# A change to a kernel

A Trainium2 kernel in raw Bass. Each change is traced through the code before it is run; then its result is given, and at the end why.

## The inputs

The reference program's inputs, by name, type and shape:

~~~text
L0_attn_x: float32 [8, 256, 128]
L0_attn_wq_sem: float32 [128, 64]
L0_attn_wk_sem: float32 [128, 64]
L0_attn_wq_geo: float32 [128, 64]
L0_attn_wk_geo: float32 [128, 64]
L0_attn_wv: float32 [128, 128]
L0_attn_wo: float32 [128, 128]
L0_attn_k_sem_null: float32 [64]
L0_attn_k_geo_null: float32 [64]
L0_attn_v_null: float32 [128]
L0_ffn_attn_norm_w: float32 [128]
L0_ffn_ffn_norm_w: float32 [128]
L0_ffn_qkv_w: float32 [128, 1536]
L0_ffn_qkv_b: float32 [1536]
L0_ffn_proj_w: float32 [1024, 128]
L0_ffn_proj_b: float32 [128]
L0_ffn_attn_sink: float32 [16]
L0_ffn_gate_w: float32 [128, 32]
L0_ffn_gate_b: float32 [32]
L0_ffn_W_up: float32 [32, 128, 256]
L0_ffn_W_down: float32 [32, 128, 128]
~~~

## The kernel

This version passes the check below. Parts that the changes do not touch are left out, as marked.

~~~python
import math
from contextlib import ExitStack
import numpy as np
import concourse.bass as bass
from concourse import mybir
ACT = mybir.ActivationFunctionType
ALU = mybir.AluOpType
AX = mybir.AxisListType
F32 = mybir.dt.float32
F32R = mybir.dt.float32r
BF16 = mybir.dt.bfloat16
U32 = mybir.dt.uint32
I32 = mybir.dt.int32
BATCH, T, D = 8, 256, 128
P = 128
TILES = BATCH * T // P
TOKENS = BATCH * T
H = 16
G = 4
KV, DH = 4, 64
QB = H * DH // P
KB = KV * DH // P
HD = 4
VD = 8
E, TOPK, DFF = 32, 4, 128
WINDOW = 128
EPS = 1e-5
# ... lines 28 to 31 left out
REGION = TOKENS
# ... lines 33 to 37 left out
PITCH = REGION + P
XROWS = E * PITCH + P
ROW = D + 8
R_W, R_ID = D, D + 1
# ... lines 42 to 46 left out
W_QK, W_V = 0, (QB + KB) * P
W_SKIP = (QB + KB) * P
W_PROJ = W_V + KV * DH
W_GATE = W_PROJ + QB * D
W_END = W_GATE + E
M_Q, M_QS, M_K, M_KS, M_V, M_O, M_END = (P * i for i in range(7))
C_B, C_BS, C_W1, C_W2, C_NULL, C_END = 0, QB + KB, 2 * (QB + KB), 2 * (QB + KB) + 1, 2 * (QB + KB) + 2, 2 * (QB + KB) + 3
R_BV = 0
R_PB = R_BV + KV * DH
R_SINK = R_PB + D
R_GB = R_SINK + H
R_VN = R_GB + E
R_END = R_VN + P
T_FFN, T_MID = 0, 4 * T
T_ID = 8 * T
T_HEAD = T_ID + P
# ... lines 63 to 65 left out
T_ANSWER = T_ROW + NBLOCKS
T_SPARE = T_ANSWER + TILES * TOPK
T_IOTA16 = T_SPARE + 1
T_ORIGIN = T_IOTA16 + TILES
T_ONE = T_ORIGIN + 1
T_END = T_ONE + P
# ... lines 72 to 76 left out
B_END = B_BASE + E
def shape_constants():
# ... lines 79 to 87 left out
    ffn = rotary(angle, DH ** -0.5, -sign) + rotary(angle, 1.0, -sign)
# ... lines 89 to 99 left out
    answer = (part + P * np.arange(TILES, dtype=f32)[None, :])[:, :, None] * TOPK + np.arange(TOPK, dtype=f32)
    answer = answer.reshape(P, TILES * TOPK)
    sixteen = np.tile(np.arange(TILES, dtype=f32) * P, (P, 1))
    table = np.concatenate(ffn + mid + [np.eye(P, dtype=f32), head, iota, blocks, first_row, answer,
                                        ANSWERS + part, sixteen, -PITCH * part - P,
# ... lines 105 to 108 left out
    before = (query < key).astype(f32)
    masks = [np.eye(P)] + [future] * 4 + [stale, future] * 2 + [before, (query <= key).astype(f32), np.ones((P, P))]
    expert = np.arange(E)[None, :]
    masks += [np.where(query < P // 2, expert * (2 * REGION // P), 2 * (expert + 1))]
# ... lines 113 to 119 stand in the diff
               OVERLAP - 5: [("step", 2)], OVERLAP - 4: [("step", 3), ("added", 0)],
               OVERLAP - 3: [("step", 4), ("added", 1)], OVERLAP - 2: [("step", 5), ("added", 2), ("stat", 1)],
               OVERLAP - 1: [("step", 6), ("step", 7), ("added", 3), ("norm", 1), ("ahead", 0)],
               OVERLAP: [("added", 4)]}
class Signals:
    def __init__(self, sems, past):
        self.sems, self.past = sems, past
    def __getitem__(self, name):
        return self.sems[name]
    def at(self, name, value):
        return self.sems[name], value + self.past[name]
# ... lines 131 to 142 left out
def primed(name):
    return int(name in PRIMED)
# ... lines 145 to 156 left out
class Frame:
    def __init__(self, now, steps, weigh):
        self.now, self.steps, self.weigh = now, steps, weigh
# ... lines 160 to 164 left out
class Board:
    def __init__(self):
        self.now, self.until, self.last = 0.0, [0.0] * SIDE, [None] * SIDE
    def frame(self, f):
        self.now = max(self.now + SCORES_US, FRAME_US * f)
    def take(self, kind, freed):
        bank = min(range(SIDE), key=lambda b: (self.until[b], b))
        takes, read_after = HOLD_US[kind]
        self.now = max(self.now, self.until[bank]) + takes
        self.until[bank] = self.now + read_after
# ... lines 175 to 181 stand in the diff
        self.values = KV * DH if ffn else P
        self.lag = lag = 1 if ffn else 2
        rope = [("rope", i) for i in range(self.ropes)]
        value = [("value", 0), ("value", 1)]
        self.front = [("turn_x", 0)] + (rope + value if ffn else
                                        rope + value + [("null", 0), ("null", 1)])
        at = [-1, 0, 1, 2, 3, 4, 5, 6] if ffn else [4, 5, 5, 6, 6, 7, 7]
        self.halves = 2 if ffn else 1
        self.slots = UNITS + (15 if ffn else 5)
        steps = [[] for _ in range(self.slots)]
        for lt in range(4):
            for half in range(self.halves):
                steps[4 * lt + (6 if ffn else 7)].append((0, "spread", self.halves * lt + half))
            steps[4 * lt + 8].append((0, "project", lt))
            if ffn:
                steps[4 * lt + 10].append((0, "turn_h", lt))
                steps[4 * lt + 11].append((0, "gate", lt))
                steps[4 * lt + 14].append((0, "place", lt))
        fronts = {}
# ... lines 201 to 206 stand in the diff
        self.turned, self.result = {}, {}
        self.ahead = [step for k, (b, *step) in fronts.pop(-1, [])]
    def piece(self, what, n):
        if what in ("step", "ahead"):
            kind, arg = (self.front if what == "step" else self.ahead)[n]
            self.side.append(self.bank_for(kind, self.freed_by(0, what == "ahead", kind, arg)))
    def frames(self):
        return UNITS * (ROUNDS - 1) + self.slots
    def frame(self, f):
        ffn, lag, fronts, steps, n = self.ffn, self.lag, self.fronts, self.steps, len(self.side)
        now = [(k, f - UNITS * k) for k in range(ROUNDS) if 0 <= f - UNITS * k < self.slots]
        todo = fronts.get(f, []) + [(k, step) for k, s in now for step in steps[s]]
# ... lines 219 to 222 left out
        for k, step in todo[0:1]:
# ... lines 224 to 238 left out
        for k, step in todo[1:]:
# ... lines 240 to 243 left out
    def step(self, frame, k, step, n):
        ahead, kind, arg = step
# ... lines 246 to 270 left out
def build(nc, x, table, masks, ffn_w, mid_w, columns, rows, w_up, w_down, out):
    routed = nc.dram_tensor("routed", (XROWS, ROW), F32).ap()
    by_half = nc.dram_tensor("by_half", (P, D), F32).ap()
    null_by_half = nc.dram_tensor("null_by_half", (P, 1), F32).ap()
    answers = nc.dram_tensor("answers", (ANSWERS, D), F32).ap()
    by_block = nc.dram_tensor("by_block", (NBLOCKS * P, D), F32).ap()
    with ExitStack() as ctx:
        def sb(name, shape, dt=F32):
            return ctx.enter_context(nc.sbuf_tensor(name, shape, dt))
        def sem(name):
            return ctx.enter_context(nc.semaphore(name))
        ps = ctx.enter_context(nc.psum_tensor("ps", [P, 8, 512], F32))
        BANK_SIDE = 4
        BANK_UP, BANK_XT, BANK_HT, BANK_Y = 0, 4, 5, 6
        xr = sb("xr", [P, TILES * D])
        tb = sb("tb", [P, T_END])
        mk = sb("mk", [P, B_END], BF16)
        wf = sb("wf", [P, W_END])
        wm = sb("wm", [P, M_END])
        col = sb("col", [P, C_END])
        row = sb("row", [P, R_END])
        ident = tb[:, T_ID:T_ID + P]
        head_mask = tb[:, T_HEAD:T_HEAD + H]
        iota = tb[:, T_IOTA:T_IOTA + E]
        neg_sink = sb("neg_sink", [P, H])
        bias_col = sb("bias_col", [P, QB + KB])
        null_q = sb("null_q", [P, H])
        nothing = sb("nothing", [P, ROW])
        stat = sb("stat", [P, 2, 6])
# ... lines 300 to 302 left out
        minus_half = sb("minus_half", [P, 4])
        eps = sb("eps", [P, 1])
# ... lines 305 to 307 left out
        xT = sb("xT", [P, T])
# ... lines 309 to 332 left out
        null_v = sb("null_v", [P, 1])
# ... lines 334 to 350 left out
        minus_one = sb("minus_one", [P, 1])
        pairs = sb("pairs", [P, 2, E])
        picked = sb("picked", [P, E], BF16)
        earlier = sb("earlier", [P, E], BF16)
# ... lines 355 to 370 left out
        spot = sb("spot", [P, TILES * TOPK], U32)
# ... lines 372 to 375 left out
        vz = shared[:, 2 * H * T:2 * H * T + 4 * H * 32].rearrange("p (s c h w) -> p s c h w", s=2, c=2, h=H)
# ... lines 377 to 380 left out
        last_answers = shared[:, 0:TILES * TOPK * D].rearrange("p (t r) -> p t r", t=TILES)
        queries = qT[:, :, :, :].rearrange("p a b c -> p (a b c)")
        rows_in = queries[:, 0:XSLOTS * GROUP * ROW].rearrange("p (s g d) -> p s g d", s=XSLOTS, g=GROUP)
        probs = prob[:, :, :, :].rearrange("p a b c -> p (a b c)")
# ... lines 385 to 390 stand in the diff
        cleared = sem("cleared")
        permuted = sem("permuted")
        pads_zero = sem("pads_zero")
        padded = sem("padded")
        tail_fetched = [sem(f"tail_fetched{b}") for b in range(BATCH)]
        tail_step = sem("tail_step")
        prep = sem("prep")
        stored = sem("stored")
        mid_sems = {s: sem(f"mid_{s}") for s, n in ATTENTION_SIGNALS.items() if n[1]}
# ... lines 400 to 406 stand in the diff
        def walk(first, mid, last):
            for what in FFN_START:
# ... lines 409 to 414 stand in the diff
            for f in range(max(layers[1].frames(), OVERLAP + layers[2].frames())):
                if f < layers[1].frames():
                    mid(1, f)
                for what in EARLY_START.get(f, ()):
                    last(0, *what)
                if f >= OVERLAP:
                    last(1, f - OVERLAP)
            yield 1
# ... lines 423 to 429 stand in the diff
        def mid_signals(L):
            return layers[1].signals if L is layers[2] else None
        def side_of(L, use):
            return ps[:, BANK_SIDE + L.side[use][0], :]
        def take(L, steps, front_step, tail_step):
            for k, (ahead, kind, arg), use in steps:
                misc = side_of(L, use)
                if ahead:
                    front_step(2 * k + ahead, ahead % 2, misc, use, kind, arg)
                else:
                    tail_step(k, misc, use, kind, arg)
        def front(L, front_step, what, n):
            if what in ("step", "ahead"):
                b = int(what == "ahead")
# ... lines 444 to 471 left out
        def later(b):
            return b > 0
        def sent(number, slot, turns):
            return (f"y_sent{slot}", 16 * GROUP * turns) if number else (f"stored{slot}", 16 * turns)
        def keys(lt):
            return P * (lt % 2 + 1)
        def by_head(cols):
            return cols.rearrange("p (g h) -> p g h", g=G)
# ... lines 480 to 484 left out
        @block.sync
        def _(sp):
            tokens = x.rearrange("b (t p) d -> p (b t) d", p=P)
# ... lines 488 to 519 stand in the diff
                    r = L.ropes * b + i
                    sp.wait_ge(*S.at("sine_ready", r + 1))
                    for n in range(2):
                        sp.dma_start(swapped[n:P:2, r % RING, :], rot_b[1 - n:P:2, r % RING, :])\
                            .then_inc(S[f"swapped{r % RING}"], 16)
                def load_experts(e, down):
                    W = moe[layers.index(L) // 2]
                    two = slice(e, e + 2)
                    if down:
                        sp.dma_start(by_expert[:, two, 2 * DFF:EW], w_down[two].rearrange("e f d -> f e d"))\
                            .then_inc(W["w_loaded"], 16)
                    else:
                        sp.dma_start(by_expert[:, two, 0:2 * DFF], w_up[two].rearrange("e d f -> d e f"))\
                            .then_inc(W["w_loaded"], 16)
                def run(whole, *what):
# ... lines 535 to 540 stand in the diff
                        swap_pairs(b, i)
                    if L.ffn and 8 <= f < 8 + E:
                        if f == 8 and L is layers[2]:
                            sp.wait_ge(*mid_signals(L).at("y_full", 2 * BATCH))
                        load_experts((f - 8) // 2 * 2, f % 2)
                return run
            def experts(number):
                S = moe[number]
                L = layers[2 * number]
                sp.wait_ge(pads_zero, 16)
                sp.wait_ge(*S.at("plan_step", 4))
                for n in range(4):
                    sp.wait_ge(*L.signals.at(f"sent{n}", BATCH * 32))
                def row_offsets(g):
                    _, values = nc.values_load_multi_w_load_instructions(
                        block_rows[0:1, GROUP * g:GROUP * (g + 1)], engines=(mybir.EngineType.SP,), min_val=0,
                        max_val=XROWS - P)
                    return values
                for g in range(NGROUPS):
                    rows = row_offsets(g)
                    if g >= XSLOTS:
                        old = g - XSLOTS
                        sp.wait_ge(*S.at(*sent(number, old % YSLOTS, old // YSLOTS + 1)))
                    for b, at in enumerate(rows):
                        sp.dma_start(rows_in[:, g % XSLOTS, b, :], routed[bass.ds(at, P), :])\
# ... lines 566 to 572 stand in the diff
                    .then_inc(tail_fetched[b], 16)
            for b in range(BATCH):
                sp.wait_ge(tail_step, 4 * (b + 1))
                sp.dma_start(out[b].rearrange("(t p) d -> p t d", p=P),
                             xr[:, b * T:(b + 1) * T].rearrange("p (t d) -> p t d", d=D)).then_inc(stored, 16)
# ... lines 578 to 585 stand in the diff
                    if L.side[use][1]:
                        owner, name, value = L.side[use][1]
                        pe.wait_ge(*owner.at(name, value))
                def front_step(b, par, misc, use, kind, i):
                    side_free(use)
                    if kind == "turn_x":
                        pe.wait_ge(*S.at("normed", 2 * b + 2))
                        for t in range(2):
# ... lines 594 to 599 stand in the diff
                        else:
                            pair = ((wm[:, M_K:], wm[:, M_KS:]), (wm[:, M_Q:], wm[:, M_QS:]))[i]
                        for n, w in enumerate(pair):
                            last = pe.matmul(misc[:, n * T:(n + 1) * T], w[:, 0:P], xT[:, :], start=True, stop=True)
                    elif kind == "value":
                        if not later(b) and L is layers[0]:
                            pe.wait_ge(loaded_second, 16 * LOADS[1])
                        w = wf[:, W_V:W_V + KV * DH] if L.ffn else wm[:, M_V:M_V + P]
                        last = pe.matmul(misc[:, 0:L.values], xT[:, i * P:(i + 1) * P], w, start=True, stop=True)
                    elif kind == "null":
                        pe.wait_ge(*S.at("q_ready", b + 1))
                        last = pe.matmul(misc[:, 0:H], mid_q[:, par, i * P:(i + 1) * P], null_q[:, :],
# ... lines 612 to 649 left out
                def ffn_scores(k, s, half):
# ... lines 651 to 653 left out
                    if half == 0:
# ... lines 655 to 659 left out
                        for side in range(2):
                            to = ps[:, bank + side, :].rearrange("p (h k) -> p h k", h=2)[:, :, 0:keys(lt)]
# ... lines 662 to 664 left out
                    pe.wait_ge(*S.at("q_ready", G * b + g + 1))
                    pe.wait_ge(*S.at("k_ready", b + 1))
                    for n in range(2):
                        for side in range(2):
                            rows = slice(DH * side, DH * side + DH)
# ... lines 670 to 673 left out
                def mid_scores(k, s, half):
                    b, j, lt, g = 2 * k + s // 8, s // 8, s // 4, s % 4
                    if half == 0:
# ... lines 677 to 679 left out
                        pe.wait_ge(*S.at("k_ready", G * b + g + 1))
# ... lines 681 to 686 left out
                    if behind:
                        to = ps[:, bank + n, :]
                    else:
# ... lines 690 to 692 left out
                        to = ps[:, bank, 256 * n:256 * n + 256]
                    to = to.rearrange("p (h k) -> p h k", h=2)
# ... lines 695 to 712 left out
                def weigh(k, s, use):
                    b, j, lt, g = 2 * k + s // 8, s // 8, s // 4, s % 4
                    pe.wait_ge(*S.at("pT_ready", UNITS * k + s + 1))
                    if lt % 2:
                        pe.wait_ge(*S.at("pT1_ready", G * b + g + 1))
# ... lines 718 to 739 left out
                        last.then_inc(S["y_full"], 1)
                def run(whole, *what):
                    if not whole:
# ... lines 743 to 748 stand in the diff
                    take(L, frame.steps[0:1], front_step, tail_step)
                    if frame.unit(0):
                        scores(k, s, 1)
# ... lines 752 to 760 left out
            def experts(number):
# ... lines 762 to 764 left out
                pe.wait_ge(*L.signals.at("pick_ready", TILES))
                pe.wait_ge(*L.signals.at("picked", TILES - 1))
                pe.wait_ge(*L.signals.at("place_step", 3 * TILES))
# ... lines 768 to 793 left out
                def ups(g, at):
# ... lines 795 to 797 left out
                    for b in range(GROUP):
                        to = ps[:, BANK_UP + 2 * (g % 2) + b // 2, 256 * (b % 2):256 * (b % 2) + 256]
# ... lines 800 to 834 left out
        @block.vector
        def _(dve):
            for sems in (ffn_sems, mid_sems):
# ... lines 838 to 865 stand in the diff
                    for t in range(2):
                        xt = xr[:, b * T + t * P:b * T + t * P + P]
                        dve.bn_stats(stat[:, t, :], xt).then_inc(S["stats"], 1)
                def moments(b):
                    for t in range(2):
                        dve.bn_aggr(mv[:, t, :], stat[:, t, :]).then_inc(S["moments"], 1)
                    dve.wait_ge(*S.at("moments", 2 * b + 2))
                    dve.tensor_scalar(powers[:, 0, :], mv[:, :, 1], EPS, None, ALU.add).then_inc(S["pow_ready"], 1)
                    if L.ffn:
                        dve.tensor_scalar(powers[:, 1, :], mv[:, :, 1], 1.0 + EPS, EPS * EPS, ALU.mult, ALU.add)\
                            .then_inc(S["pow_ready"], 1)
                def norm(b):
# ... lines 878 to 884 left out
                    for t in range(2):
                        xt = xr[:, b * T + t * P:b * T + t * P + P]
                        dve.tensor_scalar(xn[:, t, :], xt, mv[:, t, 0:1], rstd[:, 0, t:t + 1], ALU.subtract,
                                          ALU.mult).then_inc(S["xn_ready" if L.ffn else "normed"], 1)
                    if L.ffn:
                        for t in range(2):
                            xt = xr[:, b * T + t * P:b * T + t * P + P]
                            dve.tensor_scalar(hh[:, t, :], xt, mv[:, t, 0:1], rstd[:, 1, t:t + 1], ALU.subtract,
                                              ALU.mult).then_inc(S["normed"], 1)
                def rotated(b, i, misc, to, angle, ready):
# ... lines 895 to 897 left out
                    elif later(b):
                        dve.wait_ge(*S.at("q_ready", G * (b - 1) + i + 1))
# ... lines 900 to 914 left out
                def front_step(b, par, misc, use, kind, i):
# ... lines 916 to 918 left out
                    elif kind == "rope":
# ... lines 920 to 922 left out
                        for n, to in enumerate((rot_a, rot_b)):
                            src, angle = misc[:, n * T:(n + 1) * T], tb[:, t0 + n * T:t0 + (n + 1) * T]
                            dve.tensor_tensor(to[:, i, 0:T], src, angle, ALU.mult).then_inc(S["rot_ready"], 1)
                    elif kind == "value":
# ... lines 927 to 932 left out
                        else:
                            if not later(b) and i == 0:
                                dve.wait_ge(*S.at("vz_zero", 1))
                            to = vz[:, par, i, :, :].rearrange("p (g h) (m d) -> p g h m d", g=G, d=VD)
# ... lines 937 to 980 left out
                def tail_step(k, misc, use, kind, arg):
# ... lines 982 to 992 left out
                    elif kind == "spread":
                        dve.wait_ge(*S.at("yraw_ready", tile + 1))
                        dve.scalar_tensor_tensor(nully[:, :], misc[:, P:2 * P], null_v[:, 0:1], yraw[:, lt % 2, 0:P],
                                                 ALU.mult, ALU.add).then_inc(S["null_step"], 1)
                        dve.wait_ge(*S.at("null_step", tile + 1))
                        dve.tensor_tensor(yT[:, 0:P], misc[:, 0:P], nully[:, :], ALU.mult).then_inc(S["yT_ready"], 1)
# ... lines 999 to 1003 left out
                    elif kind == "project":
                        dve.tensor_tensor(xt, misc[:, 0:D], xt, ALU.add).then_inc(S["x1_ready"], 1)
                    elif kind == "gate":
# ... lines 1007 to 1013 left out
                        dve.tensor_scalar(ntop[:, :], top8[:, 0:1], -1.0, None, ALU.mult).then_inc(S["top_shift"], 1)
# ... lines 1015 to 1023 left out
                    elif kind == "place":
# ... lines 1025 to 1027 left out
                        dve.tensor_tensor(ranks[:, :, :], picks[:, :, :], misc[:, 0:E].unsqueeze(1).broadcast_to(shape),
                                          ALU.mult).then_inc(S["place_step"], 1)
# ... lines 1030 to 1035 left out
                def combine(b, par):
                    dve.wait_ge(*S.at(f"fetched{par}", 128 * (b // 2 + 1)))
                    for n in range(TOPK):
# ... lines 1039 to 1041 left out
                        dve.tensor_tensor(xt, answer[:, par, :, n * D:(n + 1) * D], xt, ALU.add)\
                            .then_inc(S["combined"], 1)
                    dve.wait_ge(*S.at("combined", 4 * b + 4))
                    dve.sem_inc(S["settled"], 1)
                def start(what, n):
                    if what == "stat":
# ... lines 1048 to 1058 stand in the diff
                    if not whole:
# ... lines 1060 to 1068 stand in the diff
                    if not early:
                        take(L, frame.steps[0:1], front_step, tail_step)
                    if frame.unit(0):
                        k, s = frame.unit(0)
# ... lines 1073 to 1093 left out
            def experts(number):
# ... lines 1095 to 1107 left out
                dve.tensor_copy(nb[:, :], nb_one[:, 0:1].broadcast_to([E, P])).then_inc(S["nb_step"], 1)
# ... lines 1109 to 1122 left out
                dve.scalar_tensor_tensor(block_row[:, :], plan[:, 0, :], float(PITCH), tb[:, T_ROW:T_ROW + NBLOCKS],
                                         ALU.mult, ALU.add).then_inc(S["plan_step"], 1)
# ... lines 1125 to 1185 left out
                if number:
                    for b in range(BATCH):
                        dve.wait_ge(tail_fetched[b], 16)
                        xt = xr[:, b * T:(b + 1) * T].rearrange("p (t d) -> p t d", t=2)
                        for n in range(TOPK):
                            if n:
                                dve.wait_ge(tail_step, 4 * b + n)
                            dve.tensor_tensor(xt, last_answers[:, 2 * b:2 * b + 2, n * D:(n + 1) * D], xt, ALU.add)\
# ... lines 1194 to 1196 left out
        def _(act):
            act.dma_start(wf[:, QB * P:(QB + KB) * P], ffn_w[:, QB * P:(QB + KB) * P]).then_inc(loaded_first, 16)
            for c in (0, 8 * DH):
                for side in range(2):
# ... lines 1201 to 1211 stand in the diff
                    tile = 4 * k + lt
                    act.wait_ge(*S.at("rms_ready", tile + 1))
                    if later(k):
                        act.wait_ge(*S.at(f"sent{lt}", 64 * k))
                    act.activation(row_out[:, lt, :, 0:D], x1[:, :].unsqueeze(1).broadcast_to([P, TOPK, D]), ACT.Copy,
                                   scale=rms[:, 0:1]).then_inc(S["h2_ready"], 1)
                def front_step(b, par, misc, use, kind, i):
                    if kind == "turn_x":
                        act.wait_ge(*S.at("misc_full", use + 1))
                        if L.ffn:
                            act.activation(xT[:, :], misc[:, 0:T], ACT.Copy, scale=col[:, C_W1:C_W1 + 1])\
# ... lines 1223 to 1261 left out
                def tail_step(k, misc, use, kind, arg):
                    lt = arg
                    tile = 4 * k + lt
                    if kind == "project" and L.ffn:
                        act.wait_ge(*S.at("x1_ready", tile + 1))
                        act.activation(junk[:, :], x1[:, :], ACT.Square, scale=D ** -0.5, accum_out=msq[:, :])\
                            .then_inc(S["square_ready"], 1)
                    elif kind == "turn_h":
                        act.wait_ge(*S.at("misc_full", use + 1))
                        act.activation(h2T[:, :], misc[:, 0:P], ACT.Copy, scale=col[:, C_W2:C_W2 + 1])\
# ... lines 1272 to 1275 left out
                            .then_inc(S["top_exp"], 1)
                def run(whole, *what):
                    if not whole:
# ... lines 1279 to 1284 stand in the diff
                        use = frame.weigh
                        copy_y(k, s, use)
                    copies = frame.unit(L.lag) and frame.unit(L.lag)[1] // 4 % 2
# ... lines 1288 to 1303 left out
            def experts(number):
                S = moe[number]
                def copy_x(g):
# ... lines 1307 to 1309 left out
                    act.activation(eT[:, g % 2, :, :], ps[:, BANK_XT, :].rearrange("p (b d) -> p b d", b=GROUP),
                                   ACT.Copy, scale=col[:, C_W2:C_W2 + 1]).then_inc(S["xT_ready"], 1)
# ... lines 1312 to 1329 left out
                        silu(g + 1)
                    if not number and g >= 2:
                        store(g - 2)
# ... lines 1333 to 1341 stand in the diff
                    if kind == "rope" and not L.ffn:
                        pool.wait_ge(*S.at("rot_ready", 2 * (L.ropes * b + i) + 2))
                        if later(b):
# ... lines 1345 to 1351 left out
                def add_swapped(b, i):
                    r = L.ropes * b + i
                    pool.wait_ge(*S.at("cosine_ready", r + 1))
                    pool.wait_ge(*S.at(f"swapped{r % RING}", 32 * (r // RING + 1)))
                    if later(b):
                        pool.wait_ge(*S.at("scores_full", 8 * (b - 1)))
                    to = qT[:, b % 2, 2 * i - 2:2 * i, :] if i else keyT[:, b % 2, :, :]
                    pool.tensor_tensor(to.rearrange("p n t -> p (n t)"), rot_a[:, r % RING, :], swapped[:, r % RING, :], ALU.add)\
                        .then_inc(S["q_ready" if i else "k_ready"], 1)
                def residual_base(b, par):
# ... lines 1362 to 1367 stand in the diff
                def spread_keys(b, par, g):
                    pool.wait_ge(*S.at("kT_ready", b + 1))
                    shape = [P, 4, T]
                    pool.tensor_tensor(
                        kz[:, par, 4 * g:4 * g + 4, :], kT[:, :].unsqueeze(1).broadcast_to(shape),
                        head_mask[:, 4 * g:4 * g + 4].unsqueeze(2).broadcast_to(shape), ALU.mult)\
# ... lines 1374 to 1376 left out
                def root(b):
                    n = 2 if L.ffn else 1
                    pool.wait_ge(*S.at("pow_ready", n * b + n))
                    if later(b):
# ... lines 1381 to 1384 left out
                def rms_norm(k, lt):
                    tile = 4 * k + lt
                    pool.wait_ge(*S.at("square_ready", tile + 1))
                    pool.tensor_tensor(msq_eps[:, :], msq[:, :], eps[:, :], ALU.add).then_inc(S["rms_step"], 1)
# ... lines 1389 to 1392 left out
                def pick(k, lt):
                    tile = 4 * k + lt
                    step = 2 * tile
# ... lines 1396 to 1401 left out
                    pool.wait_ge(*S.at("pick_step", step + 2))
# ... lines 1403 to 1410 left out
                    pool.tensor_tensor(row_out[:, lt, :, R_W:R_W + 1].rearrange("p k w -> p (k w)"), etop[:, :],
                                       rsum[:, 0:1].broadcast_to([P, TOPK]), ALU.mult).then_inc(S["row_ready"], 1)
                def send(k, lt, n):
                    tile = 4 * k + lt
                    if n == 0:
# ... lines 1416 to 1419 left out
                        if tile < TILES - 1:
                            pool.tensor_tensor(earlier[:, :], earlier[:, :], picked[:, :], ALU.add).then_inc(S["picked"], 1)
# ... lines 1422 to 1453 left out
                def run(whole, *what):
# ... lines 1455 to 1458 left out
                    if f == 0 and L is layers[0]:
                        pool.wait_ge(loaded_second, 16 * LOADS[1])
# ... lines 1461 to 1504 left out
def kernel(**inputs):
# ... lines 1506 to 1516 left out
    ffn_w = np.concatenate([qkv[:, :nqk], partners(qkv[:, :nqk], 2, False), qkv[:, nqk:], proj, a["ffn_gate_w"]], axis=1)
# ... lines 1518 to 1520 left out
    mid_w = np.concatenate([joint("q", False), joint("q", True), joint("k", False), joint("k", True),
                            a["attn_wv"], a["attn_wo"]], axis=1)
    null = np.concatenate([a["attn_k_sem_null"], a["attn_k_geo_null"]])[:, None]
    columns = np.concatenate([bias[:nqk].reshape(-1, P).T, partners(bias[:nqk], 2, False).reshape(-1, P).T,
                              a["ffn_attn_norm_w"][:, None], a["ffn_ffn_norm_w"][:, None], null], axis=1)
    rows = np.concatenate([bias[nqk:], a["ffn_proj_b"], a["ffn_attn_sink"], a["ffn_gate_b"], a["attn_v_null"]])[None, :]
    table, masks = shape_constants()
# ... lines 1528 to 1539 left out
~~~

## The check

Each version is built for the chip and then run in the instruction-level simulator with its race detector on. The run must end, and the outputs must be finite and agree with the reference within bounds. A version can fail by a data race, a semaphore race, a deadlock, NaN or inf, wrong values, a read of memory that it has not written, or a refusal by the build. The simulator fills memory that was never written with NaN and refuses most reads of bytes that still belong to an earlier tile.

## Change 1, to the kernel above

~~~diff
--- before.py
+++ after.py
@@ -113,7 +113,8 @@
     return np.ascontiguousarray(table, dtype=f32), np.concatenate(masks, axis=1).astype(np.dtype("bfloat16"))
 FFN_STEPS, MID_STEPS = 1 + 1 + G + 2, 1 + 2 + 2 + 2
 FFN_START = [("stat", 0), ("norm", 0)] + [("step", n) for n in range(FFN_STEPS)] + \
-    [("added", n) for n in range(1 + G)] + [("stat", 1), ("norm", 1), ("ahead", 0)]
+    [("added", n) for n in range(1 + G)]
+SECOND_START = {0: [("stat", 1), ("norm", 1), ("ahead", 0)]}
 MID_START = [("stat", 0), ("norm", 0)] + [("step", n) for n in range(MID_STEPS)] + [("spread", 0)]
 OVERLAP = UNITS * ROUNDS
 EARLY_START = {OVERLAP - 8: [("stat", 0)], OVERLAP - 7: [("norm", 0)], OVERLAP - 6: [("step", 0), ("step", 1)],
@@ -175,7 +176,7 @@
         owner, self.last[bank] = self.last[bank], freed
         return bank, owner
 class Layer:
-    def __init__(self, ffn, signals, board, begin):
+    def __init__(self, ffn, signals, board, begin, alone=False):
         self.ffn, self.signals, self.board, self.begin = ffn, signals, board, begin
         self.ropes = 1 + G if ffn else 2
         self.width = DH if ffn else VD
@@ -201,6 +202,7 @@
         for b in range(1, BATCH):
             k = (b - 1) // 2
             for step, slot in zip(self.front, at):
+                slot += int(alone and b == 1 and step[0] == "rope")
                 fronts.setdefault(8 * (b - 1) + slot, []).append((k, (b - 2 * k,) + step))
         self.fronts, self.steps = fronts, steps
         self.plan, self.side = [], []
@@ -385,6 +387,9 @@
         eT, sg, eh, ehT = (probs[:, 1024 * n:1024 * (n + 1)].rearrange("p (s g d) -> p s g d", s=2, g=GROUP)
                            for n in range(4))
         ey = yraw[:, :, :].rearrange("p a b -> p (a b)").rearrange("p (s g d) -> p s g d", s=YSLOTS, g=GROUP)
+        loaded_rows = sem("loaded_rows")
+        loaded_ident = sem("loaded_ident")
+        constants = sem("constants")
         loaded_first = sem("loaded_first")
         loaded_second = sem("loaded_second")
         loaded_third = sem("loaded_third")
@@ -400,7 +405,7 @@
         ffn_sems = {s: sem(f"ffn_{s}") for s, n in ATTENTION_SIGNALS.items() if n[0]}
         expert_sems = {s: sem(f"expert_{s}") for s in EXPERT_SIGNALS}
         alone, shared_board = Board(), Board()
-        layers = [Layer(True, Signals(ffn_sems, {s: primed(s) for s in ffn_sems}), alone, 0),
+        layers = [Layer(True, Signals(ffn_sems, {s: primed(s) for s in ffn_sems}), alone, 0, True),
                   Layer(False, Signals(mid_sems, {s: primed(s) for s in mid_sems}), shared_board, 0),
                   Layer(True, Signals(ffn_sems, {s: primed(s) + int(BATCH * ATTENTION_SIGNALS[s][0])
                                                  for s in ffn_sems}), shared_board, OVERLAP)]
@@ -409,6 +414,8 @@
                 first(0, *what)
             for f in range(layers[0].frames()):
                 first(1, f)
+                for what in SECOND_START.get(f, ()):
+                    first(0, *what)
             yield 0
             for what in MID_START:
                 mid(0, *what)
@@ -423,7 +430,7 @@
         for n in walk(*([lambda frame, *what, L=L: L.frame(*what) if frame else L.piece(*what) for L in layers])):
             pass
         moe = [Signals(expert_sems, {s: 0 for s in expert_sems}), Signals(expert_sems, EXPERT_SIGNALS)]
-        LOADS = 10, 11, 5
+        LOADS = 7, 12, 5
         def program(eng, attention, experts):
             for n in walk(*[attention(L) for L in layers]):
                 experts(n)
@@ -488,32 +495,27 @@
             stream = xr[:, :].rearrange("p (c d) -> p c d", d=D)
             def load(to, source, group):
                 sp.dma_start(to, source).then_inc(group, 16)
-            load(stream[:, 0:4, :], tokens[:, 0:4, :], loaded_first)
-            load(tb[:, T_ID:T_END], table[:, T_ID:T_END], loaded_first)
-            load(col[:, :], columns, loaded_first)
+            load(stream[:, 0:2, :], tokens[:, 0:2, :], loaded_rows)
+            load(tb[:, T_ID:T_END], table[:, T_ID:T_END], loaded_ident)
+            load(col[:, :], columns, loaded_ident)
+            load(tb[:, T_FFN:T_MID], table[:, T_FFN:T_MID], loaded_first)
             load(row[:, :], rows.broadcast_to([P, R_END]), loaded_first)
-            load(tb[:, T_FFN:T_MID], table[:, T_FFN:T_MID], loaded_first)
             load(wf[:, W_V:W_PROJ], ffn_w[:, W_SKIP + W_V:W_SKIP + W_PROJ], loaded_second)
+            load(mk[:, :], masks, loaded_second)
+            load(stream[:, 2:4, :], tokens[:, 2:4, :], loaded_second)
             load(wf[:, W_GATE:W_END], ffn_w[:, W_SKIP + W_GATE:W_SKIP + W_END], loaded_second)
-            for h in range(4):
-                sp.dma_start(by_half.rearrange("(h g d) n -> h g d n", h=4, g=G)[h],
-                             mid_w[:, M_O:M_END].rearrange("(g h d) n -> h g d n", g=G, h=4)[h]).then_inc(permuted, 16)
-                sp.dma_start(null_by_half.rearrange("(h g d) n -> h g d n", h=4, g=G)[h],
-                             rows[0, R_VN:R_VN + P].rearrange("(g h d n) -> h g d n", g=G, h=4, n=1)[h]).then_inc(permuted, 16)
-            for c in (W_PROJ, W_PROJ + 4 * D):
-                for side in range(2):
-                    for n in range(2):
-                        load(wf[DH * side:DH * side + DH, c:c + 4 * D]
-                             .rearrange("p (b n d) -> p n b d", b=2, n=2)[:, n, :, :],
-                             ffn_w[DH * n:DH * n + DH, W_SKIP + c:W_SKIP + c + 4 * D]
-                             .rearrange("p (s b d) -> p s b d", s=2, b=2)[:, side, :, :], loaded_second)
-            load(mk[:, :], masks, loaded_second)
-            load(stream[:, 4:TILES, :], tokens[:, 4:TILES, :], loaded_third)
-            load(tb[:, T_MID:T_ID], table[:, T_MID:T_ID], loaded_third)
-            load(wm[:, 0:M_O], mid_w[:, 0:M_O], loaded_third)
-            sp.wait_ge(permuted, 128)
-            load(wm[:, M_O:M_END], by_half, loaded_third)
-            load(null_v[:, :], null_by_half, loaded_third)
+            def load_rest():
+                for h in range(4):
+                    sp.dma_start(by_half.rearrange("(h g d) n -> h g d n", h=4, g=G)[h],
+                                 mid_w[:, M_O:M_END].rearrange("(g h d) n -> h g d n", g=G, h=4)[h]).then_inc(permuted, 16)
+                    sp.dma_start(null_by_half.rearrange("(h g d) n -> h g d n", h=4, g=G)[h],
+                                 rows[0, R_VN:R_VN + P].rearrange("(g h d n) -> h g d n", g=G, h=4, n=1)[h]).then_inc(permuted, 16)
+                load(stream[:, 4:TILES, :], tokens[:, 4:TILES, :], loaded_third)
+                load(tb[:, T_MID:T_ID], table[:, T_MID:T_ID], loaded_third)
+                load(wm[:, 0:M_O], mid_w[:, 0:M_O], loaded_third)
+                sp.wait_ge(permuted, 128)
+                load(wm[:, M_O:M_END], by_half, loaded_third)
+                load(null_v[:, :], null_by_half, loaded_third)
             def attention(L):
                 S = L.signals
                 def swap_pairs(b, i):
@@ -535,6 +537,8 @@
                     if not whole:
                         if L.ffn and what[0] == "step" and L.front[what[1]][0] == "rope":
                             swap_pairs(0, L.front[what[1]][1])
+                            if L is layers[0] and L.front[what[1]][1] == L.ropes - 1:
+                                load_rest()
                         return
                     f, frame = what[0], L.plan[what[0]]
                     for b, i, use in ropes_of(L, frame.steps):
@@ -566,7 +570,6 @@
                             .then_inc(S[f"x_loaded{g % XSLOTS}"], 16)
                 for n in range(YSLOTS):
                     sp.wait_ge(*S.at(*sent(number, n, NGROUPS // YSLOTS)))
-            sp.wait_ge(cleared, 1)
             program(sp, attention, experts)
             for b in range(BATCH):
                 sp.dma_start(last_answers[:, 2 * b:2 * b + 2, :], answers.rearrange("(t p k) d -> p t (k d)", p=P, k=TOPK)[:, 2 * b:2 * b + 2, :])\
@@ -578,8 +581,7 @@
             sp.wait_ge(stored, 16 * BATCH)
         @block.tensor
         def _(pe):
-            pe.wait_ge(loaded_first, 16 * LOADS[0])
-            pe.wait_ge(prep, 11)
+            pe.wait_ge(loaded_ident, 32)
             def attention(L):
                 S = L.signals
                 def side_free(use):
@@ -594,6 +596,8 @@
                             last = pe.transpose(misc[:, t * P:(t + 1) * P], (hh if L.ffn else xn)[:, t, :], ident)
                     elif kind == "rope":
                         pe.wait_ge(*S.at("xT_ready", b + 1))
+                        if not later(b) and L is layers[0]:
+                            pe.wait_ge(loaded_first, 16 * LOADS[0])
                         if L.ffn:
                             at = W_QK + block_of(i) * P
                             pair = wf[:, at:], wf[:, at + P:]
@@ -743,6 +747,8 @@
                         front(L, front_step, *what)
                         return
                     frame = L.plan[what[0]]
+                    if what[0] == 0 and L is layers[0]:
+                        pe.wait_ge(prep, 9)
                     if frame.unit(0):
                         k, s = frame.unit(0)
                         scores(k, s, 0)
@@ -838,28 +844,29 @@
                 for name in PRIMED:
                     if name in sems:
                         dve.sem_inc(sems[name], 1)
+            dve.memset(eps[:, :], EPS).then_inc(constants, 1)
+            dve.memset(minus_one[:, :], -1.0).then_inc(constants, 1)
+            dve.memset(minus_half[:, :], -0.5).then_inc(constants, 1)
+            dve.memset(earlier[:, :], 0.0).then_inc(prep, 1)
             dve.memset(nothing[:, :], 0.0).then_inc(padded, 1)
             dve.memset(row_out[:, :, :, :].rearrange("p a b c -> p (a b c)"), 0.0)
-            dve.memset(earlier[:, :], 0.0).then_inc(prep, 1)
-            dve.wait_ge(loaded_first, 16 * LOADS[0])
-            dve.wait_ge(padded, 1)
-            dve.tensor_copy(nothing[:, R_ID:R_ID + 1].bitcast(U32), tb[:, T_SPARE:T_SPARE + 1]).then_inc(cleared, 1)
-            sinks = row[:, R_SINK:R_SINK + H].rearrange("p (a s b n) -> p a b s n", a=2, s=2, b=2)
-            for a in range(2):
-                dve.tensor_scalar(neg_sink[:, 8 * a:8 * a + 8].rearrange("p (b s n) -> p b s n", b=2, s=2),
-                                  sinks[:, a, :, :, :], -1.0, None, ALU.mult).then_inc(prep, 1)
-            for side in range(2):
-                for n in range(2):
-                    rows = slice(DH * side, DH * side + DH)
-                    to = bias_col[rows, 0:QB].rearrange("p (a b n) -> p a b n", a=2, b=2)[:, :, :, n]
-                    src = col[DH * n:DH * n + DH, C_B:C_B + QB].rearrange("p (a s b) -> p a s b", a=2, s=2)
-                    dve.tensor_copy(to, src[:, :, side, :]).then_inc(prep, 1)
-            dve.tensor_copy(bias_col[:, QB:QB + KB], col[:, C_B + QB:C_B + QB + KB]).then_inc(prep, 1)
-            dve.tensor_scalar(null_q[:, :], head_mask, col[:, C_NULL:C_NULL + 1], None, ALU.mult).then_inc(prep, 1)
-            dve.memset(eps[:, :], EPS).then_inc(prep, 1)
-            dve.memset(minus_one[:, :], -1.0)
-            dve.memset(minus_half[:, :], -0.5).then_inc(prep, 1)
-            dve.wait_ge(prep, 11)
+            def prepare():
+                dve.wait_ge(loaded_first, 16 * LOADS[0])
+                dve.wait_ge(padded, 1)
+                dve.tensor_copy(nothing[:, R_ID:R_ID + 1].bitcast(U32), tb[:, T_SPARE:T_SPARE + 1]).then_inc(cleared, 1)
+                sinks = row[:, R_SINK:R_SINK + H].rearrange("p (a s b n) -> p a b s n", a=2, s=2, b=2)
+                for a in range(2):
+                    dve.tensor_scalar(neg_sink[:, 8 * a:8 * a + 8].rearrange("p (b s n) -> p b s n", b=2, s=2),
+                                      sinks[:, a, :, :, :], -1.0, None, ALU.mult).then_inc(prep, 1)
+                for side in range(2):
+                    for n in range(2):
+                        rows = slice(DH * side, DH * side + DH)
+                        to = bias_col[rows, 0:QB].rearrange("p (a b n) -> p a b n", a=2, b=2)[:, :, :, n]
+                        src = col[DH * n:DH * n + DH, C_B:C_B + QB].rearrange("p (a s b) -> p a s b", a=2, s=2)
+                        dve.tensor_copy(to, src[:, :, side, :]).then_inc(prep, 1)
+                dve.tensor_copy(bias_col[:, QB:QB + KB], col[:, C_B + QB:C_B + QB + KB]).then_inc(prep, 1)
+                dve.tensor_scalar(null_q[:, :], head_mask, col[:, C_NULL:C_NULL + 1], None, ALU.mult).then_inc(prep, 1)
+                dve.wait_ge(prep, 9)
             def attention(L):
                 S = L.signals
                 def statistics(b):
@@ -1048,11 +1055,18 @@
                         if not L.ffn:
                             dve.memset(vz[:, :, :, :, :].rearrange("p s c h w -> p (s c h w)"), 0.0).then_inc(S["vz_zero"], 1)
                             combine(0, 0)
+                        if L is layers[0]:
+                            if n:
+                                dve.wait_ge(loaded_second, 16 * LOADS[1])
+                            else:
+                                dve.wait_ge(loaded_rows, 16)
                         statistics(n)
                         dve.wait_ge(*S.at("stats", 2 * n + 2))
                         moments(n)
                     elif what == "norm":
                         norm(n)
+                        if L is layers[0] and n == 0:
+                            prepare()
                     else:
                         front(L, front_step, what, n)
                 def run(whole, *what):
@@ -1060,9 +1074,8 @@
                         start(*what)
                         return
                     f, frame = what[0], L.plan[what[0]]
-                    if f == 0 and L is layers[0]:
+                    if f == 2 and L is layers[0]:
                         dve.wait_ge(loaded_third, 16 * LOADS[2])
-                        dve.wait_ge(loaded_second, 16 * LOADS[1])
                     early = ropes_of(L, frame.steps[0:1])
                     for b, i, use in early:
                         sines(b, i, use)
@@ -1201,11 +1214,18 @@
                     act.dma_start(wf[:, c:c + 8 * DH].rearrange("p (m s d) -> p m s d", s=2, d=DH)[:, :, side, :],
                                   ffn_w[:, c:c + 8 * DH].rearrange("p (s m d) -> p s m d", s=2, d=DH)[:, side, :, :])\
                         .then_inc(loaded_first, 16)
-            act.wait_ge(loaded_first, 16 * LOADS[0])
-            act.wait_ge(prep, 11)
-            act.wait_ge(cleared, 1)
-            act.dma_start(routed.rearrange("(e r) w -> r e w", r=P)[:, 0:XROWS // P:PITCH // P, :],
-                          nothing[:, :].unsqueeze(1).broadcast_to([P, E + 1, ROW])).then_inc(pads_zero, 16)
+            for c in (W_PROJ, W_PROJ + 4 * D):
+                for side in range(2):
+                    for n in range(2):
+                        act.dma_start(wf[DH * side:DH * side + DH, c:c + 4 * D]
+                             .rearrange("p (b n d) -> p n b d", b=2, n=2)[:, n, :, :],
+                             ffn_w[DH * n:DH * n + DH, W_SKIP + c:W_SKIP + c + 4 * D]
+                             .rearrange("p (s b d) -> p s b d", s=2, b=2)[:, side, :, :]).then_inc(loaded_second, 16)
+            act.wait_ge(loaded_ident, 32)
+            def blank_pads():
+                act.wait_ge(cleared, 1)
+                act.dma_start(routed.rearrange("(e r) w -> r e w", r=P)[:, 0:XROWS // P:PITCH // P, :],
+                              nothing[:, :].unsqueeze(1).broadcast_to([P, E + 1, ROW])).then_inc(pads_zero, 16)
             def attention(L):
                 S = L.signals
                 def write_rows(k, lt):
@@ -1279,6 +1299,8 @@
                         front(L, front_step, *what)
                         return
                     frame = L.plan[what[0]]
+                    if what[0] == 6 and L is layers[0]:
+                        blank_pads()
                     take(L, frame.steps[0:1], front_step, tail_step)
                     if frame.unit(L.lag + 1):
                         k, s = frame.unit(L.lag + 1)
@@ -1333,9 +1355,7 @@
             program(act, attention, experts)
         @block.gpsimd
         def _(pool):
-            pool.wait_ge(cleared, 1)
-            pool.wait_ge(loaded_first, 16 * LOADS[0])
-            pool.wait_ge(prep, 11)
+            pool.wait_ge(constants, 3)
             def attention(L):
                 S = L.signals
                 def front_step(b, par, misc, use, kind, i):
@@ -1362,6 +1382,9 @@
                     pool.wait_ge(*S.at("xn_ready", 2 * b + 2))
                     if b > 2:
                         pool.wait_ge(*S.at("x1_ready", 2 * b - 4))
+                    if not later(b) and L is layers[0]:
+                        pool.wait_ge(loaded_first, 16 * LOADS[0])
+                        pool.wait_ge(cleared, 1)
                     for t in range(2):
                         last = pool.tensor_tensor(base[:, b % 3, t, :], xn[:, t, :], row[:, R_PB:R_PB + D], ALU.add)
                     last.then_inc(S["base_ready"], 1)
~~~

### Trace

1. Hunks in order.
- `FFN_START` loses `("stat", 1), ("norm", 1), ("ahead", 0)`, which move to `SECOND_START` frame 0.
- `Layer` gains `alone`, which shifts the b = 1 rope slots by one.
- New semaphores: `loaded_rows`, `loaded_ident`, `constants`.
- `layers[0]` gets `alone=True`; `walk` runs `SECOND_START` after each first-layer frame.
- `LOADS` becomes 7, 12, 5.
- SP: loads are regrouped, `load_rest` is called after the last rope swap, and the `cleared` wait goes.
- PE: the head waits become `loaded_ident` 32; `loaded_first` is waited at rope and `prep` 9 at frame 0.
- DVE: constants come first; `prepare()` runs after `norm(0)`; stat waits are per n; `loaded_third` moves to frame 2.
- ACT: eight `W_PROJ` loads are issued here, then a `loaded_ident` wait; `blank_pads` runs at frame 6.
- Pool: the head wait becomes `constants` 3; `residual_base` waits `loaded_first` and `cleared`.

2. Do the counts meet?
- `loaded_first`: SP sends `tb[:, T_FFN:T_MID]` and `row`, 2. ACT sends 1 + 2 x 2 = 5. Total 7, value 112.
- `loaded_second`: SP sends `W_V`, `mk`, stream 2:4 and `W_GATE`, 4. ACT sends 2 x 2 x 2 = 8. Total 12, value 192.
- `loaded_third`: stream 4:16, `T_MID`, `wm` twice, `null_v`, 5.
- `loaded_ident`: `tb[:, T_ID:T_END]` and `col`, 32.
- `permuted`: 4 x 2 DMAs, 128.
- `prep`: `earlier` 1, sinks 2, bias 4, bias tail 1, `null_q` 1, total 9.
- `constants`: 3.
Every total equals its wait.

3. Does the moved `ahead` disturb side numbering? The first front takes 1 + 5 + 2 = 8 uses, 0 to 7. `at` puts b = 1 ropes at slots 0..4; the shift makes them 1..5, with values at 5 and 6. Frame 0 then has no front step, the earliest tail step is slot 6, and weighing comes at `L.lag + 1`, two frames after its unit. Frame 0 therefore takes no side use and `ahead` stays use 8. At frame 5 rope 4 is appended before value 0, so the rope is still `frame.steps[0]`. The last rope precedes unit 11, which wants `q_ready` 8. The pool's frame lines that add swapped rows are left out; nothing printed contradicts the new slots.

4. Can the new order deadlock? SP issues the early loads with no wait, then `swap_pairs(0, i)`. After i = 4 it runs `load_rest`, which waits only on its own eight DMAs. DVE stat 0 needs `loaded_rows` 16. `root(0)` on Pool needs `constants` 3, incremented before any DVE wait. `prepare()` needs `loaded_first` 112, whose sources wait for nothing, and `padded` 1 from DVE itself. Pool's `residual_base(0)` needs `cleared`, which `prepare()` gives without needing Pool again. PE at frame 0 needs `prep` 9, already given. No cycle appears.

5. Are stream rows loaded before use? Batch 0 is tiles 0:2, covered by `loaded_rows`. Batch 1 is tiles 2:4, covered by `loaded_second` 192 in stat 1. Batch 2 turns at slot 7; its statistics call is in left-out lines. It likely comes a few frames before that turn, after the frame 2 wait on `loaded_third` 80.

6. PE operands. `turn_x` reads `ident` after `loaded_ident` 32. Rope reads `wf` after `loaded_first` 112. The first value step waits `loaded_second` 192, which covers `W_V`, `mk`, `W_PROJ` and `W_GATE` before frame 0. Closed for PE.

7. Row and constant readers. `residual_base` reads `row` after `loaded_first`; `root` has `minus_half` and `rms_norm` has `eps` behind `constants`. `row_out` and `earlier` are cleared by DVE ahead of the instruction that raises `cleared`, and Pool waits `cleared` in `residual_base(0)`. ACT writes `row_out` after `rms_ready`, which Pool raises later still. Sink bias reaches ACT through DVE's `sink_shift`, and DVE itself waits `prep` 9 at the end of `prepare()`. `blank_pads` waits `cleared` before reading `nothing`.

8. DVE operands in `prepare()`. Among the reads are:
- `tb[:, T_SPARE:T_SPARE + 1]`
- `row[:, R_SINK:...]`
- `col[..., C_B:C_B + QB]`
- `head_mask` with `col[:, C_NULL:C_NULL + 1]`
`T_SPARE` and `T_HEAD` both lie in `T_ID:T_END`. Which DMAs write them? `load(tb[:, T_ID:T_END], ..., loaded_ident)` and `load(col[:, :], columns, loaded_ident)`. The wait in front is `dve.wait_ge(loaded_first, 16 * LOADS[0])`, and `loaded_first` now counts `T_FFN:T_MID`, `row` and the five `wf` pieces only.

9. Does another edge reach DVE from `loaded_ident`? The new name is waited on by PE and ACT only. Before `prepare()` DVE has waited `loaded_rows`, its own `stats` and `moments`, and what `norm(0)` needs from Pool's root. Pool has waited `constants` 3, raised by DVE memsets, and `pow_ready`, raised by DVE. PE's first work waits `normed`, raised in the same `norm(0)`, so nothing from PE or ACT has come back. The unchanged left-out lines of `norm` cannot name a semaphore created by this diff.

10. Does queue order close it? Both ident loads are issued by SP before the `T_FFN` load. The Trainium skill's DMA page says that completion is not FIFO per issuing engine and that placing two DMAs on one queue is no substitute for the completion semaphore. The same page says a semaphore write from one SDMA engine lands after that engine's earlier writes, and 128-partition loads use all 16 engines, so on the chip the bytes may well be present. Whether the detector grants that per-engine edge is not shown. With no semaphore edge, the DMA writes of `T_SPARE`, `T_HEAD` and `col` stand unordered against the DVE reads. The former code counted these loads in `loaded_first`, so the edge was lost when they moved group.

11. Weighing. Counts, side use numbers and the start order hold. The fault met first is the DVE read of `tb[:, T_SPARE:T_SPARE + 1]`, followed by the `col` and `head_mask` reads, each unordered with its load. A NaN read is less likely, because the ident loads are issued earlier than the awaited ones. The forecast is a data race, with doubt only over how far the detector credits DMA queue order.

Verdict before the run: it fails with a data race (chance of passing: 35 in 100).

### Result

The version passed the check. It also gave the right result on a Trainium2 chip.

## Why change 1 passed

A near version failed with a data race:

~~~text
RaceCondition: Single-core race (core 0)
WRITE(xT) without proper synchronization with prior op READ(xT) which is PE instruction #152, but this WRITE is only synchronized with PE instructions through #149.
Prior Instruction I-3447 :  PE Matmult wait:S[ffn_v_ready]>=3 out=[dt.float32@ps_set+2048:[[4096, 128], [1, 256]]] in=[dt.float32@wf_set+1280:[[2592, 128], [1, 256]], dt.float32@xT_set+128:[[256, 128], [1, 128]]] start_tensor_calc=True stop_tensor_calc=True tile_size=(128, 128) tile_position=(0, 0)  update:S[ffn_misc_full]++1
[cut]
~~~

From that version to this one:

~~~diff
--- before.py
+++ after.py
@@ -115,6 +115,5 @@
 FFN_START = [("stat", 0), ("norm", 0)] + [("step", n) for n in range(FFN_STEPS)] + \
     [("added", n) for n in range(1 + G)]
-SECOND_START = {0: [("stat", 1)], 1: [("norm", 1), ("ahead", 0)]}
-LATER = 2
+SECOND_START = {0: [("stat", 1), ("norm", 1), ("ahead", 0)]}
 MID_START = [("stat", 0), ("norm", 0)] + [("step", n) for n in range(MID_STEPS)] + [("spread", 0)]
 OVERLAP = UNITS * ROUNDS
@@ -204,5 +203,5 @@
             k = (b - 1) // 2
             for step, slot in zip(self.front, at):
-                slot += LATER if alone and b == 1 and slot >= 0 else 0
+                slot += int(alone and b == 1 and step[0] == "rope")
                 fronts.setdefault(8 * (b - 1) + slot, []).append((k, (b - 2 * k,) + step))
         self.fronts, self.steps = fronts, steps
~~~

The riskiest place is the slot shift of batch 1. `xT` is one `[P, T]` buffer, and `at` gives slots 0 to 4 to its ropes, 5 and 6 to its values, and 7 to batch 2's `turn_x` (8 - 1). Ropes and values read `xT`; ACT rewrites it after `act.wait_ge(*S.at("misc_full", use + 1))`, which covers only PE work up to that transpose. `slot += int(alone and b == 1 and step[0] == "rope")` moves ropes to 1 to 5 and leaves values at 5 and 6, ahead of 7.

The near version added `LATER = 2` to every nonnegative slot, so value 1 went to 8, behind `turn_x` at 7. Its message shows this: the prior read is a matmul on `wf_set+1280` (`W_V` = 10 x 128) and `xT_set+128`, the second half, while the write is synchronized only through #149, before #152. The rule comes from the code: the last `xT` reader must precede the next transpose on PE.

The DVE reads of `col` and `tb[:, T_SPARE:T_SPARE + 1]` also held. SP issues those loads before the `T_FFN` load. By the DMA page each engine's increment lands after that engine's earlier writes, and 128-partition transfers use all 16 engines. That the detector counts this order is likely, since no printed semaphore gives the edge.

The trace in hindsight. Steps 10 and 11 went wrong. Step 10 cited the strongly ordered increment and the 16 engines, then called the writes unordered and the edge lost because "Whether the detector grants that per-engine edge is not shown"; step 11 built the forecast of a data race on that. The printed shapes make the page's case complete: the `T_ID:T_END`, `col`, `T_FFN:T_MID` and `row` destinations all span 128 partitions, the latter two are issued later on the same queue, and 112 needs every increment of both. The warning about completion order concerns a later DMA that uses fewer engines, or a DMA reading an earlier one's bytes, which is not this case. Steps 8 and 9 were right that no separate semaphore edge is printed.

Step 3 asked only about side numbering, the rope's place at `frame.steps[0]` and `q_ready`. It placed the values at 5 and 6 but never compared them with batch 2's `turn_x` at 7, nor asked who still reads `xT`. `at`, the single `xT` buffer and the `misc_full` wait would have shown that margin. The counts in step 2 recount correctly.

To carry over. When front steps are moved to later slots, check that the last reader of a single buffer such as `xT` still precedes the next batch's refill. When a load leaves a counted group, check whether a later full-width load on the same queue, using the same 16 engines, still covers it before calling it unordered.
